# A change to a kernel

A Trainium2 kernel in raw Bass. Each change is traced through the code before it is run; then its result is given, and at the end why.

## The inputs

From the reference program:

~~~python
kernel_name = 'mk_dlrm_tower_d1_rec_r8_e823e0'
~~~

The reference program's inputs, by name, type and shape:

~~~text
r_dense_features: float32 [512, 128]
ids: int32 [512, 26]
tbl_0: float32 [12500, 128]
tbl_1: float32 [1250, 128]
tbl_2: float32 [125000, 128]
tbl_3: float32 [1000, 128]
tbl_4: float32 [12500, 128]
tbl_5: float32 [1250, 128]
tbl_6: float32 [1250, 128]
tbl_7: float32 [1000, 128]
tbl_8: float32 [12500, 128]
tbl_9: float32 [1000, 128]
tbl_10: float32 [1250, 128]
tbl_11: float32 [12500, 128]
tbl_12: float32 [1250, 128]
tbl_13: float32 [1250, 128]
tbl_14: float32 [1000, 128]
tbl_15: float32 [1000, 128]
tbl_16: float32 [1250, 128]
tbl_17: float32 [12500, 128]
tbl_18: float32 [1250, 128]
tbl_19: float32 [1250, 128]
tbl_20: float32 [12500, 128]
tbl_21: float32 [12500, 128]
tbl_22: float32 [1000, 128]
tbl_23: float32 [1000, 128]
tbl_24: float32 [1250, 128]
tbl_25: float32 [1250, 128]
W_top1: float32 [607, 512]
b_top1: float32 [512]
W_top2: float32 [512, 256]
b_top2: float32 [256]
W_top3: float32 [256, 1]
~~~

## The kernel

This version passes the check below.

~~~python
import concourse.bass as bass
from concourse import mybir
from concourse.alu_op_type import AluOpType as ALU
from contextlib import ExitStack
P = 128
BATCH, F, D = 512, 26, 128
H1, H2 = 512, 256
TILES = BATCH // P
TABLE_ROWS = [12500, 1250, 125000, 1000, 12500, 1250, 1250, 1000, 12500, 1000, 1250, 12500, 1250,
              1250, 1000, 1000, 1250, 12500, 1250, 1250, 12500, 12500, 1000, 1000, 1250, 1250]
ROWS = 1000
LOOKUPS = 6
ONEHOT = [f for f in range(F) if TABLE_ROWS[f] == ROWS][:LOOKUPS]
LATE_TILE = 2
GATHERED = [f for f in range(F) if f not in ONEHOT]
SLOT_FEATURE = [None] + ONEHOT + GATHERED
LATE_SLOT = len(ONEHOT)
SLOTS = len(SLOT_FEATURE)
WIDTH = 32
FIRST_GATHERED = 1 + len(ONEHOT)
FULL = ROWS // P
REST = ROWS - FULL * P
CHUNKS = FULL + 1
SPANS = [(slice(0, FULL), P), (FULL, REST)]
PARTS = 3
TABLE_SLOTS = 3
WARM_UP = 8
GROUP = 4
def groups_of(tile):
    slots = list(range(FIRST_GATHERED if tile >= LATE_TILE else LATE_SLOT, SLOTS))
    out, end = [], []
    if tile == TILES - 1:
        end = [[slots.pop()]]
    while slots:
        n = GROUP - (len(slots) % GROUP > 0)
        out.append(slots[:n])
        del slots[:n]
    return out + end
GROUPS = [groups_of(c) for c in range(TILES)]
def lookup_columns(t):
    return slice(LATE_TILE * P if 1 + t == LATE_SLOT else 0, BATCH)
QUAD = 4
QUADS = P // QUAD
UNIT = 4
UNITS = QUADS // UNIT
MOVING = SLOTS - 1
CUTS = [(0, 1, 1), (1, 3, 4), (4, 3, 7), (7, 3, 10), (10, 4, 14), (14, 4, 18), (18, 4, 22), (22, 4, 26)]
CUT_CELL = [sum(n * w for _, n, w in CUTS[:cut]) for cut in range(len(CUTS) + 1)]
CHUNKS_OF_PAIRS = CUT_CELL[-1] // P
HIGH_CUTS, LOW_CUTS = [7, 6, 5], [4, 3, 2, 1, 0]
HIGH = CUTS[HIGH_CUTS[-1]][0]
def pair_row_places():
    def source(i, j):
        a, b = SLOT_FEATURE[i], SLOT_FEATURE[j]
        if a is None:
            return D + b
        a, b = min(a, b), max(a, b)
        return D + F + a * (F - 1) - a * (a - 1) // 2 + (b - a - 1)
    return [(CUT_CELL[cut] + (jj - first) * width + i, source(i, jj + 1))
            for cut, (first, n, width) in enumerate(CUTS)
            for jj in range(first, first + n) for i in range(jj + 1)]
def schedule():
    last = len(ONEHOT) - 1
    group = [[("group", c, g) for g in range(len(GROUPS[c]))] for c in range(TILES)]
    dots = [[("dots", c, u) for u in range(UNITS)] for c in range(TILES)]
    prepare = [("prepare", t, 0) for t in range(len(ONEHOT))]
    onehot = [("onehot", t, 0) for t in range(len(ONEHOT))]
    out = [prepare[0], prepare[1]]
    early = list(group[0])
    for t in range(last):
        out.append(onehot[t])
        if t + 2 < last:
            out.append(prepare[t + 2])
        if t == 0:
            out.append(("dense", 0, 0))
        else:
            out += early[:1]
            del early[:1]
        if t == 3:
            out.append(("fold", 0, 0))
    out += early
    for c in range(TILES):
        pack, pairs, hidden1, hidden2, score = (
            [(step, c, 0)] for step in ("pack", "pairs", "hidden1", "hidden2", "score"))
        scored = [("score", c - 1, 0)] if c else []
        out += dots[c]
        if c == TILES - 1:
            out += [("hidden1_dense", c, 0)] + pack + scored + pairs + hidden1 + hidden2 + score
            break
        g = group[c + 1]
        late = [onehot[last]] if c == LATE_TILE - 1 else []
        if c == TILES - 2:
            out += pack + scored + g[0:1] + late + pairs + g[1:3] + hidden1 + g[3:4] + hidden2 + g[4:]
        elif c:
            out += pack + scored + g[0:3] + pairs + g[3:4]
            if c == LATE_TILE - 2:
                out.append(prepare[last])
            out += hidden1 + g[4:] + late + hidden2
        else:
            out += pack + g[0:4] + pairs + g[4:5]
            if c == LATE_TILE - 2:
                out.append(prepare[last])
            out += hidden1 + g[5:] + hidden2
    return out
SCHEDULE = schedule()
LAST_TILE = TILES - 1
FEATURE_ITEMS = [s for s in SCHEDULE if s[0] in ("onehot", "group")]
def is_early_lookup(item):
    return item[0] == "onehot" and lookup_columns(item[1]).start == 0
RING = 3
RING_ITEMS = [s for s in FEATURE_ITEMS if not is_early_lookup(s)]
EARLY_LOOKUPS = [s for s in FEATURE_ITEMS if is_early_lookup(s)]
def evacuator(item):
    kind, c, g = item
    if kind == "onehot" or c == 0 and kind == "group":
        return "scalar"
    return "vector" if g % 2 else "scalar"
def evacuations(items):
    return {who: sum(evacuator(x) == who for x in items) for who in ("vector", "scalar")}
def last_user(item):
    line = EARLY_LOOKUPS if item in EARLY_LOOKUPS else RING_ITEMS
    n = line.index(item) - RING
    if n < 0:
        return None
    who = evacuator(line[n])
    return who, evacuations(FEATURE_ITEMS[:FEATURE_ITEMS.index(line[n]) + 1])[who]
def before(item):
    return evacuations([x for x in SCHEDULE[:SCHEDULE.index(item)] if x in FEATURE_ITEMS])
def dlrm_tower(nc, ids_dram, dense_dram, onehot_ids_dram, tables, w1_dram, w2_dram, small_dram, out):
    F32, BF16, F16, I32 = mybir.dt.float32, mybir.dt.bfloat16, mybir.dt.float16, mybir.dt.int32
    ACT = mybir.ActivationFunctionType
    ctx = ExitStack()
    with ctx:
        def sb(name, shape, dt):
            return ctx.enter_context(nc.sbuf_tensor(name, shape, dt))
        def sem(name):
            return ctx.enter_context(nc.semaphore(name))
        nt = len(ONEHOT)
        ids = sb("ids", [P, TILES * F], I32)
        gathered = sb("gathered", [P, TILES, SLOTS - LATE_SLOT, D], F32)
        ident = sb("ident", [P, P], F32)
        row_id = sb("row_id", [P, CHUNKS], F32)
        id_words = sb("id_words", [P, 2, BATCH], I32)
        id_half = sb("id_half", [P, 2, BATCH], F16)
        table = sb("table", [P, TABLE_SLOTS, CHUNKS, D], F32)
        rest = sb("rest", [P, 2, CHUNKS, D], F32)
        low = sb("low", [P, 2, CHUNKS, D], BF16)
        hot = sb("hot", [P, 2, CHUNKS, BATCH], BF16)
        feat = sb("feat", [P, BATCH, WIDTH], F32)
        dense_t = sb("dense_t", [P, BATCH], F32)
        dots = sb("dots", [P, 2, MOVING, QUADS], F32)
        turned = sb("turned", [P, MOVING, WIDTH], F32)
        packed = sb("packed", [P, CHUNKS_OF_PAIRS * P], F32)
        pairs = sb("pairs", [P, 2, CHUNKS_OF_PAIRS, P], F32)
        h1 = sb("h1", [P, H1 // P, BATCH], F32)
        h2 = sb("h2", [P, H2 // P, BATCH], F32)
        w1 = sb("w1", [P, CHUNKS_OF_PAIRS + 2, H1], F32)
        w1_dense = sb("w1_dense", [P, H1], F32)
        w2 = sb("w2", [P, H1 // P, H2], F32)
        small = sb("small", [P, 8], F32)
        y = sb("y", [1, BATCH], F32)
        ring = [ctx.enter_context(nc.psum_tensor(f"ring{i}", [P, 512], F32)) for i in range(RING)]
        dot_banks = [ctx.enter_context(nc.psum_tensor(f"dots{i}", [P, 512], F32)) for i in range(RING)]
        bank_a = ctx.enter_context(nc.psum_tensor("bank_a", [P, 512], F32))
        bank_b = ctx.enter_context(nc.psum_tensor("bank_b", [P, 512], F32))
        ids_in, dense_in, small_in, w1_in, w2_in = (sem(n) for n in (
            "ids_in", "dense_in", "small_in", "w1_in", "w2_in"))
        ident_made, rows_made, ident_zero = sem("ident_made"), sem("rows_made"), sem("ident_zero")
        id_words_in = [sem(f"id_words_in{i}") for i in range(2)]
        id_half_made = sem("id_half_made")
        hot_made = sem("hot_made")
        table_in = [sem(f"table_in{i}") for i in range(TABLE_SLOTS)]
        rest_made, low_made = sem("rest_made"), sem("low_made")
        gather_in = [[sem(f"gather_in{c}_{g}") for g in range(len(GROUPS[c]))] for c in range(TILES)]
        ring_full, lookup_full = sem("ring_full"), sem("lookup_full")
        feat_put = {"vector": sem("feat_put_vector"), "scalar": sem("feat_put_scalar")}
        pads_zero, dense_put = sem("pads_zero"), sem("dense_put")
        dots_full = sem("dots_full")
        dots_put = {"vector": sem("dots_put_vector"), "scalar": sem("dots_put_scalar")}
        turned_made = sem("turned_made")
        packed_put = {"vector": sem("packed_put_vector"), "scalar": sem("packed_put_scalar")}
        w1_dense_made = sem("w1_dense_made")
        STAGES = ("pairs", "hidden1", "hidden2")
        a_full = {s: sem(f"{s}_a_full") for s in STAGES}
        b_full = {s: sem(f"{s}_b_full") for s in STAGES}
        a_put = {s: sem(f"{s}_a_put") for s in STAGES}
        b_put = {s: sem(f"{s}_b_put") for s in STAGES}
        score_full, score_put, stored = sem("score_full"), sem("score_put"), sem("stored")
        block = ctx.enter_context(nc.Block())
        @block.sync
        def _(sp):
            sp.dma_start(ids[:, :], ids_dram).then_inc(ids_in, 16)
            def load_ids(t):
                if t >= 2:
                    sp.wait_ge(id_half_made, t - 1)
                sp.dma_start(id_words[:, t % 2, :],
                             onehot_ids_dram[t:t + 1, :].broadcast_to([P, BATCH])).then_inc(id_words_in[t % 2], 16)
            def load_table(t):
                if t >= TABLE_SLOTS:
                    sp.wait_ge(rest_made, t - TABLE_SLOTS + 1)
                    sp.wait_ge(lookup_full, t - TABLE_SLOTS + 1)
                src = tables[ONEHOT[t]]
                sp.dma_start(table[:, t % TABLE_SLOTS, 0:FULL, :],
                             src[0:FULL * P, :].rearrange("(p n) d -> p n d", n=FULL)).then_inc(table_in[t % TABLE_SLOTS], 16)
                sp.dma_start(table[0:REST, t % TABLE_SLOTS, FULL, :], src[FULL * P:ROWS, :]).then_inc(table_in[t % TABLE_SLOTS], 16)
            load_ids(0)
            load_table(0)
            sp.dma_start(dense_t[:, :], dense_dram).then_inc(dense_in, 16)
            load_ids(1)
            load_table(1)
            load_ids(2)
            load_table(2)
            sp.dma_start(w1[:, :, :], w1_dram).then_inc(w1_in, 16)
            for t in range(3, nt):
                load_ids(t)
                load_table(t)
            sp.dma_start(small[:, :], small_dram).then_inc(small_in, 16)
            sp.dma_start(w2[:, :, :], w2_dram.rearrange("(k p) n -> p k n", p=P)).then_inc(w2_in, 16)
            sp.wait_ge(score_put, TILES)
            sp.dma_start(out, y[0:1, :]).then_inc(stored, 16)
            sp.wait_ge(stored, 16)
        @block.gpsimd
        def _(pool):
            nc.gpsimd.memset(ident[:, :], 0.0).then_inc(ident_zero, 1)
            pool.wait_ge(ident_zero, 1)
            nc.gpsimd.affine_select(out=ident[:, :], in_=ident[:, :], compare_op=ALU.not_equal, fill=1.0,
                                    base=0, pattern=[[-1, P]], channel_multiplier=1).then_inc(ident_made, 1)
            nc.gpsimd.iota(row_id[:, 0:FULL], pattern=[[1, FULL]], base=0, channel_multiplier=FULL,
                           allow_small_or_imprecise_dtypes=True).then_inc(rows_made, 1)
            nc.gpsimd.iota(row_id[:, FULL:CHUNKS], pattern=[[1, 1]], base=FULL * P, channel_multiplier=1,
                           allow_small_or_imprecise_dtypes=True).then_inc(rows_made, 1)
            pool.wait_ge(ids_in, 16)
            for c in range(TILES):
                for g, slots in enumerate(GROUPS[c]):
                    for s in slots:
                        f = SLOT_FEATURE[s]
                        nc.gpsimd.indirect_dma_start(
                            out=gathered[:, c, s - LATE_SLOT, :], out_offset=None, in_=tables[f],
                            in_offset=bass.IndirectOffsetOnAxis(ap=ids[:, c * F + f:c * F + f + 1], axis=0),
                        ).then_inc(gather_in[c][g], 16)
        def top_half(words):
            if len(words.shape) == 3:
                return words.bitcast(BF16).rearrange("p n (d half) -> p n d half", half=2)[:, :, :, 1]
            return words.bitcast(BF16).rearrange("p (d half) -> p d half", half=2)[:, :, 1]
        def feature_bank(item):
            if item in EARLY_LOOKUPS:
                n = EARLY_LOOKUPS.index(item)
                return dot_banks[n % RING], lookup_full, n + 1
            n = RING_ITEMS.index(item)
            return ring[n % RING], ring_full, n + 1
        def hidden_banks(c):
            return (bank_a, bank_b) if c < LAST_TILE else (ring[0], ring[1])
        def score_bank(c):
            return {LAST_TILE - 1: ring[2], LAST_TILE: ring[1]}.get(c, bank_b)
        def put_features(engine, copy, item):
            kind, c, g = item
            bank, full, count = feature_bank(item)
            engine.wait_ge(full, count)
            if kind == "onehot":
                cols = lookup_columns(c)
                last = copy(feat[:, cols, 1 + c].rearrange("p (c q k) -> p c k q", q=QUADS, k=QUAD),
                            bank[:, cols].rearrange("p (c k q) -> p c k q", k=QUAD, q=QUADS))
            else:
                s, w = GROUPS[c][g][0], len(GROUPS[c][g])
                last = copy(feat[:, c * P:(c + 1) * P, s:s + w].rearrange("p (q k) s -> p k q s", k=QUAD),
                            bank[:, 0:w * P].rearrange("p (s k q) -> p k q s", s=w, k=QUAD))
            last.then_inc(feat_put[evacuator(item)], 1)
        def put_dots(engine, copy, c, u, quarters, who):
            n = c * UNITS + u
            engine.wait_ge(dots_full, n + 1)
            if c >= 2 and u == 0:
                engine.wait_ge(turned_made, 2 * (c - 1))
            src = dot_banks[n % RING][:, :].rearrange("p (q m) -> p q m", q=UNIT)
            for k in quarters:
                part = slice(WIDTH * k, WIDTH * (k + 1))
                last = copy(dots[part, c % 2, 0:MOVING, UNIT * u:UNIT * (u + 1)],
                            src[part, :, k * MOVING:(k + 1) * MOVING].rearrange("p q m -> p m q"))
            last.then_inc(dots_put[who], 1)
        def pack(engine, copy, c, cuts, who):
            if c:
                engine.wait_ge(b_full["pairs"], c)
            for cut in cuts:
                first, n, width = CUTS[cut]
                cells = packed[:, CUT_CELL[cut]:CUT_CELL[cut + 1]].rearrange("p (j i) -> p j i", i=width)
                copy(cells, turned[:, first:first + n, 0:width]).then_inc(packed_put[who], 1)
        @block.scalar
        def _(act):
            def relu(dst, src, bias):
                return nc.scalar.activation(dst, src, ACT.Relu, bias=bias)
            for item in SCHEDULE:
                kind, c, g = item
                if kind == "prepare":
                    act.wait_ge(id_words_in[c % 2], 16 * (c // 2 + 1))
                    if c >= 2:
                        act.wait_ge(hot_made, CHUNKS * (c - 1))
                    nc.scalar.copy(id_half[:, c % 2, :], id_words[:, c % 2, :]).then_inc(id_half_made, 1)
                elif kind == "dense":
                    act.wait_ge(dense_in, 16)
                    nc.scalar.copy(feat[:, :, 0].rearrange("p (c q k) -> p c k q", q=QUADS, k=QUAD),
                                   dense_t[:, :].rearrange("p (c k q) -> p c k q", k=QUAD, q=QUADS)).then_inc(dense_put, 1)
                elif item in FEATURE_ITEMS and evacuator(item) == "scalar":
                    put_features(act, nc.scalar.copy, item)
                elif kind == "dots":
                    put_dots(act, nc.scalar.copy, c, g, (0, 1), "scalar")
                elif kind == "pack":
                    act.wait_ge(turned_made, 2 * c + 1)
                    pack(act, nc.scalar.copy, c, HIGH_CUTS, "scalar")
                elif kind == "pairs":
                    act.wait_ge(a_full["pairs"], c + 1)
                    nc.scalar.copy(pairs[:, c % 2, 2, :], bank_a[:, 0:P]).then_inc(a_put["pairs"], 1)
                elif kind == "hidden1":
                    act.wait_ge(a_full["hidden1"], c + 1)
                    act.wait_ge(small_in, 16)
                    for n in range(2):
                        last = relu(h1[:, n, c * P:(c + 1) * P], hidden_banks(c)[0][:, n * P:(n + 1) * P], small[:, n:n + 1])
                    last.then_inc(a_put["hidden1"], 1)
        @block.vector
        def _(dve):
            def relu(dst, src, bias):
                return nc.vector.tensor_scalar(dst, src, bias, 0.0, ALU.add, ALU.max)
            nc.vector.memset(feat[:, :, SLOTS:WIDTH], 0.0).then_inc(pads_zero, 1)
            for item in SCHEDULE:
                kind, c, g = item
                if kind == "prepare":
                    dve.wait_ge(id_half_made, c + 1)
                    if c == 0:
                        dve.wait_ge(rows_made, 2)
                    if c >= 2:
                        dve.wait_ge(lookup_full, c - 1)
                    cols = lookup_columns(c)
                    for n in range(CHUNKS):
                        k = P if n < FULL else REST
                        nc.vector.tensor_scalar(hot[0:k, c % 2, n, cols], id_half[0:k, c % 2, cols],
                                                row_id[0:k, n:n + 1], None, ALU.is_equal).then_inc(hot_made, 1)
                    dve.wait_ge(table_in[c % TABLE_SLOTS], 32 * (c // TABLE_SLOTS + 1))
                    for n, k in SPANS:
                        last = nc.vector.tensor_tensor(rest[0:k, c % 2, n, :], table[0:k, c % TABLE_SLOTS, n, :],
                                                       top_half(table[0:k, c % TABLE_SLOTS, n, :]), ALU.subtract)
                    last.then_inc(rest_made, 1)
                    dve.wait_ge(rest_made, c + 1)
                    for n, k in SPANS:
                        last = nc.vector.tensor_tensor(low[0:k, c % 2, n, :], rest[0:k, c % 2, n, :],
                                                       top_half(rest[0:k, c % 2, n, :]), ALU.subtract)
                    last.then_inc(low_made, 1)
                elif item in FEATURE_ITEMS and evacuator(item) == "vector":
                    put_features(dve, nc.vector.tensor_copy, item)
                elif kind == "dots":
                    put_dots(dve, nc.vector.tensor_copy, c, g, (2, 3), "vector")
                elif kind == "fold":
                    dve.wait_ge(w1_in, 16)
                    nc.vector.tensor_tensor(w1_dense[:, :], w1[:, CHUNKS_OF_PAIRS, :], w1[:, CHUNKS_OF_PAIRS + 1, :],
                                            ALU.add).then_inc(w1_dense_made, 1)
                elif kind == "pack":
                    dve.wait_ge(dots_put["scalar"], (c + 1) * UNITS)
                    dve.wait_ge(dots_put["vector"], (c + 1) * UNITS)
                    if c:
                        dve.wait_ge(packed_put["scalar"], c * len(HIGH_CUTS))
                        dve.wait_ge(packed_put["vector"], c * len(LOW_CUTS))
                    for part in (slice(HIGH, MOVING), slice(0, HIGH)):
                        nc.vector.transpose(turned[:, part, :], dots[:, c % 2, part, :]).then_inc(turned_made, 1)
                    dve.wait_ge(turned_made, 2 * c + 2)
                    pack(dve, nc.vector.tensor_copy, c, LOW_CUTS, "vector")
                elif kind == "pairs":
                    dve.wait_ge(b_full["pairs"], c + 1)
                    nc.vector.tensor_copy(pairs[:, c % 2, 0:2, :],
                                          bank_b[:, 0:2 * P].rearrange("p (n b) -> p n b", n=2)).then_inc(b_put["pairs"], 1)
                elif kind == "hidden1":
                    dve.wait_ge(b_full["hidden1"], c + 1)
                    dve.wait_ge(small_in, 16)
                    for n in range(2):
                        last = relu(h1[:, 2 + n, c * P:(c + 1) * P], hidden_banks(c)[1][:, n * P:(n + 1) * P],
                                    small[:, 2 + n:3 + n])
                    last.then_inc(b_put["hidden1"], 1)
                elif kind == "hidden2":
                    dve.wait_ge(a_full["hidden2"], c + 1)
                    for m in range(H2 // P):
                        last = relu(h2[:, m, c * P:(c + 1) * P], hidden_banks(c)[0][:, m * P:(m + 1) * P],
                                    small[:, 4 + m:5 + m])
                    last.then_inc(a_put["hidden2"], 1)
                elif kind == "score":
                    dve.wait_ge(score_full, c + 1)
                    nc.vector.tensor_copy(y[0:1, c * P:(c + 1) * P], score_bank(c)[0:1, 0:P]).then_inc(score_put, 1)
        @block.tensor
        def _(pe):
            def first_layer(c, n, dense_part, pairs_part):
                dst = hidden_banks(c)[n // 2][:, (n % 2) * P:(n % 2 + 1) * P]
                ns = slice(n * P, (n + 1) * P)
                if dense_part:
                    last = nc.tensor.matmul(dst, w1_dense[:, ns], dense_t[:, c * P:(c + 1) * P],
                                            start=pairs_part or n % 2 == 0, stop=False, skip_group_check=True)
                if pairs_part:
                    for chunk in range(CHUNKS_OF_PAIRS):
                        last = nc.tensor.matmul(dst, w1[:, chunk, ns], pairs[:, c % 2, chunk, :], start=False,
                                                stop=(chunk == CHUNKS_OF_PAIRS - 1), skip_group_check=True)
                return last
            pe.wait_ge(ident_made, 1)
            for _ in range(WARM_UP):
                nc.tensor.matmul(bank_a[:, 0:P], ident[:, :], ident[:, :], start=True, stop=True)
            for item in SCHEDULE:
                kind, c, g = item
                cols = slice(c * P, (c + 1) * P)
                if item in FEATURE_ITEMS:
                    bank, full, _ = feature_bank(item)
                    free = last_user(item)
                    if free:
                        pe.wait_ge(feat_put[free[0]], free[1])
                if kind == "onehot":
                    pe.wait_ge(table_in[c % TABLE_SLOTS], 32 * (c // TABLE_SLOTS + 1))
                    cols = lookup_columns(c)
                    for part in range(PARTS):
                        if part == 1:
                            pe.wait_ge(rest_made, c + 1)
                        if part == 2:
                            pe.wait_ge(low_made, c + 1)
                        for n in range(CHUNKS):
                            k = P if n < FULL else REST
                            if part == 0:
                                pe.wait_ge(hot_made, CHUNKS * c + n + 1)
                                weights = top_half(table[0:k, c % TABLE_SLOTS, n, :])
                            elif part == 1:
                                weights = top_half(rest[0:k, c % 2, n, :])
                            else:
                                weights = low[0:k, c % 2, n, :]
                            last = nc.tensor.matmul(bank[:, cols], weights, hot[0:k, c % 2, n, cols],
                                                    start=(part == 0 and n == 0),
                                                    stop=(part == PARTS - 1 and n == CHUNKS - 1))
                    last.then_inc(full, 1)
                elif kind == "group":
                    pe.wait_ge(gather_in[c][g], 16 * len(GROUPS[c][g]))
                    for n, s in enumerate(GROUPS[c][g]):
                        last = nc.tensor.transpose(bank[:, n * P:(n + 1) * P], gathered[:, c, s - LATE_SLOT, :],
                                                   ident[:, :])
                    last.then_inc(full, 1)
                elif kind == "dots":
                    n = c * UNITS + g
                    if g == 0:
                        for who, count in before(item).items():
                            if count:
                                pe.wait_ge(feat_put[who], count)
                        if c == 0:
                            pe.wait_ge(pads_zero, 1)
                            pe.wait_ge(dense_put, 1)
                    if n >= RING:
                        pe.wait_ge(dots_put["scalar"], n - RING + 1)
                        pe.wait_ge(dots_put["vector"], n - RING + 1)
                    for q in range(UNIT):
                        b = c * P + (g * UNIT + q) * QUAD
                        still = feat[:, b:b + QUAD, :].rearrange("p b s -> p (b s)")
                        last = nc.tensor.matmul(dot_banks[n % RING][:, q * P:q * P + QUAD * MOVING], still,
                                                feat[:, b:b + QUAD, 1:SLOTS], start=True, stop=True)
                    last.then_inc(dots_full, 1)
                elif kind == "pairs":
                    if c:
                        pe.wait_ge(a_put["hidden2"], c)
                    pe.wait_ge(packed_put["scalar"], len(HIGH_CUTS) * (c + 1))
                    nc.tensor.transpose(bank_a[:, 0:P], packed[:, 2 * P:3 * P], ident[:, :]).then_inc(a_full["pairs"], 1)
                    if c == LAST_TILE:
                        pe.wait_ge(b_put["hidden1"], c)
                    elif c:
                        pe.wait_ge(score_put, c)
                    nc.tensor.transpose(bank_b[:, P:2 * P], packed[:, P:2 * P], ident[:, :])
                    pe.wait_ge(packed_put["vector"], len(LOW_CUTS) * (c + 1))
                    nc.tensor.transpose(bank_b[:, 0:P], packed[:, 0:P], ident[:, :]).then_inc(b_full["pairs"], 1)
                elif kind == "hidden1_dense":
                    for n in range(H1 // P):
                        first_layer(c, n, True, False)
                elif kind == "hidden1":
                    if c == 0:
                        pe.wait_ge(w1_dense_made, 1)
                    pe.wait_ge(a_put["pairs"], c + 1)
                    pe.wait_ge(b_put["pairs"], c + 1)
                    for n in range(H1 // P):
                        last = first_layer(c, n, c < LAST_TILE, True)
                        if n == 1:
                            last.then_inc(a_full["hidden1"], 1)
                    last.then_inc(b_full["hidden1"], 1)
                elif kind == "hidden2":
                    if c == 0:
                        pe.wait_ge(w2_in, 16)
                    for half, put in enumerate((a_put, b_put)):
                        pe.wait_ge(put["hidden1"], c + 1)
                        for m in range(H2 // P):
                            for n in (2 * half, 2 * half + 1):
                                last = nc.tensor.matmul(hidden_banks(c)[0][:, m * P:(m + 1) * P],
                                                        w2[:, n, m * P:(m + 1) * P], h1[:, n, cols],
                                                        start=(m == 0 and n == 0), stop=(n == H1 // P - 1),
                                                        skip_group_check=True)
                    last.then_inc(a_full["hidden2"], 1)
                elif kind == "score":
                    pe.wait_ge(a_put["hidden2"], c + 1)
                    for m in range(H2 // P):
                        last = nc.tensor.matmul(score_bank(c)[0:1, 0:P], small[:, 6 + m:7 + m], h2[:, m, cols],
                                                start=(m == 0), stop=(m == H2 // P - 1))
                    last.then_inc(score_full, 1)
def kernel(**inputs):
    import numpy as np
    import concourse.bacc as bacc
    from concourse.bass_utils import run_bass_kernel_spmd as run
    x = {name: np.asarray(a) for name, a in inputs.items()}
    w1 = x["W_top1"]
    w1_tiles = np.zeros((P, CHUNKS_OF_PAIRS + 2, H1), w1.dtype)
    for cell, row in pair_row_places():
        w1_tiles[cell % P, cell // P] = w1[row]
    w1_tiles[:, CHUNKS_OF_PAIRS] = w1[0:D]
    w1_tiles[:, CHUNKS_OF_PAIRS + 1] = w1[w1.shape[0] - D:]
    small = np.concatenate([x["b_top1"].reshape(-1, P).T, x["b_top2"].reshape(-1, P).T,
                            x["W_top3"].reshape(-1, P).T], axis=1)
    arrays = {
        "ids": x["ids"].reshape(TILES, P, F).transpose(1, 0, 2).reshape(P, TILES * F),
        "dense": x["r_dense_features"].T,
        "onehot_ids": x["ids"].T[ONEHOT],
        "w1": w1_tiles, "w2": x["W_top2"], "small": small,
    }
    arrays.update({f"tbl_{f}": x[f"tbl_{f}"] for f in range(F)})
    arrays = {name: np.ascontiguousarray(a) for name, a in arrays.items()}
    nc = bacc.Bacc("TRN2", target_bir_lowering=False, num_devices=1)
    ap = {name: nc.dram_tensor("in_" + name, a.shape, mybir.dt.from_np(a.dtype), kind="ExternalInput").ap()
          for name, a in arrays.items()}
    out = nc.dram_tensor("scores", (BATCH, 1), mybir.dt.float32, kind="ExternalOutput").ap()
    dlrm_tower(nc, ap["ids"], ap["dense"], ap["onehot_ids"], [ap[f"tbl_{f}"] for f in range(F)],
               ap["w1"], ap["w2"], ap["small"], out.rearrange("b o -> o b"))
    result = run(nc, [{"in_" + name: a for name, a in arrays.items()}], core_ids=[0])
    return result.results[0]["scores"]
~~~

## The check

Each version is built for the chip and then run in the instruction-level simulator with its race detector on. The run must end, and the outputs must be finite and agree with the reference within bounds. A version can fail by a data race, a semaphore race, a deadlock, NaN or inf, wrong values, a read of memory that it has not written, or a refusal by the build. The simulator fills memory that was never written with NaN and refuses most reads of bytes that still belong to an earlier tile.

## Change 1, to the kernel above

~~~diff
--- before.py
+++ after.py
@@ -9,9 +9,9 @@
 TABLE_ROWS = [12500, 1250, 125000, 1000, 12500, 1250, 1250, 1000, 12500, 1000, 1250, 12500, 1250,
               1250, 1000, 1000, 1250, 12500, 1250, 1250, 12500, 12500, 1000, 1000, 1250, 1250]
 ROWS = 1000
-LOOKUPS = 6
+LOOKUPS = 7
 ONEHOT = [f for f in range(F) if TABLE_ROWS[f] == ROWS][:LOOKUPS]
-LATE_TILE = 2
+LATE_TILE = 3
 GATHERED = [f for f in range(F) if f not in ONEHOT]
 SLOT_FEATURE = [None] + ONEHOT + GATHERED
 LATE_SLOT = len(ONEHOT)
~~~

### Trace

1. Diff, in order.
   - `LOOKUPS = 7`: touches `ONEHOT`, `GATHERED`, `SLOT_FEATURE`, `LATE_SLOT`, `gathered`, the `prepare`/`onehot` items, and the slots of `id_words`, `id_half`, `table`, `rest`, `low`, `hot`, with their semaphores.
   - `LATE_TILE = 3`: touches `groups_of`, `lookup_columns`, the place of the last prepare and lookup, and the ring order.

2. Shapes. Entries equal to 1000 stand at 3, 7, 9, 14, 15, 22, 23, exactly seven. `LATE_SLOT` = 7, `SLOTS` = 27 still, and `FIRST_GATHERED` = 8. Tiles 0-2 take slots 7..26 (20): five groups of 4. Tile 3 takes 8..26, pops 26, and 18 slots give 3,3,4,4,4 plus [26]: six groups. `gathered` has 20 slots and its last index is 26-7 = 19. It shrinks, and the gather semaphores fall from 23 to 21. Space closes.

3. Does the schedule contain every item once? `last` = 6. The loop runs t = 0..5, emits prepares 2..5 (`t + 2 < last`), and pops groups (0,0)..(0,4) at t = 1..5. `c == LATE_TILE - 2` is c = 1, whose `elif c:` branch appends `prepare[last]`. `late` is filled at c = 2, and the `TILES - 2` branch does use `late`. With five groups, c = 0 has `g[5:]` empty; c = 1 emits g[0:3], g[3], g[4]. Tile 3's six groups go out as g[0], g[1:3], g[3], g[4:]. Nothing is lost or doubled.

4. Is feature slot 7 complete? `lookup_columns(6)` is 384:512. Tiles 0-2 get slot 7 from their first group; tile 3 gets it from `onehot` 6 through `feat[:, cols, 1 + c]`. The rearrangement has c = 1, q = 32, k = 4, matching 128 columns on both sides. The matmul writes `bank[:, 384:512]` and only those columns are read. No gap.

5. Can id loads overrun? `load_ids(6)` waits `id_half_made` >= 5, so ids 4 have left slot 0. ACT waits `id_words_in[0]` for 16*4 = 64 (loads 0,2,4,6) and `hot_made` >= 40, which covers prepare 4's reads of `id_half` slot 0. Each earlier load is confirmed by ACT before the next, so a mixed count cannot pass the wait.

6. Table slot 0 now has a third occupant. `load_table(6)` waits `rest_made` >= 4 and `lookup_full` >= 4: DVE and PE are both done with table 3. Both waits follow that table's `table_in[0]` >= 64. Users of table 6 wait 32*3 = 96. Two DMAs of one load share the semaphore, but only the full count is awaited. Middle trip: t = 4 waits 2 and 2, releasing table 1. Closed.

7. `hot`, `rest`, `low` slot 0 at prepare 6: DVE waits `lookup_full` >= 5, the fifth early lookup (t = 4), before writing. Early lookups now are t = 0..5, so the count reaches 6. PE then waits `hot_made` >= 48+n+1, `rest_made` >= 7 and `low_made` >= 7. The final `hot_made` is 56. Every count is attainable.

8. Is there a cycle? SP reaches `small` and `w2` after load 6, whose waits concern prepare 4 and lookup 3, both before dots 0. `hidden1` of tile 0 therefore is not awaited by SP. Prepare 5 follows lookup 3 and needs `lookup_full` >= 4: met. Prepare 6 at c = 1 needs only earlier work. All engines walk one order.

9. Dot banks: six lookups use banks 0,1,2,0,1,2. Lookups 3, 4, 5 wait for the evacuation three back. Lookup 5 now leaves bank 2, which dots 2 overwrites without its own RING wait. At dots 0 PE waits `before(item)` on scalar: 6 lookups + 5 groups = 11, which includes lookup 5's `feat_put`. Closed.

10. Ring: 21 groups plus lookup 6 give 22 items, so group (3,5) moves from ring[2] to ring[0], the bank that `hidden1_dense` of tile 3 writes. Is it evacuated? Dots (3,0) comes first and waits the full vector and scalar counts, so all three ring banks are free. `ring_full` and `feature_bank` count the same list, and lookup 6 is counted there rather than in `lookup_full`. `score_bank(2)` = ring[2] is safe by the same wait.

11. Values: `pair_row_places` follows the new `SLOT_FEATURE`, sorting a and b, and `onehot_ids` uses the same `ONEHOT`. Table 23 has 1000 rows, so ids up to 999 fit fp16 exactly; three bf16 parts carry the fp32 value. Late writes touch `feat` columns 384:512 while tile 2 reads 256:384: disjoint. Bank_a and bank_b keep their order of stages.

12. No fault found. The riskiest new access is the third use of table slot 0, closed by `sp.wait_ge(lookup_full, t - TABLE_SLOTS + 1)` with its `rest_made` twin; next is the shifted ring[0], closed by the `before(item)` wait. A pass is forecast.

Verdict before the run: it passes the check (chance of passing: 95 in 100).

### Result

The version passed the check.

## Why change 1 passed

A near version read memory that it had not written, or went out of bounds:

~~~text
RuntimeError: Attempt to read data for sbuf tensor feat (id: 16) accessed memory that's partially uninitialized
~~~

From that version to this one:

~~~diff
--- before.py
+++ after.py
@@ -10,7 +10,7 @@
               1250, 1000, 1000, 1250, 12500, 1250, 1250, 12500, 12500, 1000, 1000, 1250, 1250]
 ROWS = 1000
-LOOKUPS = 6
+LOOKUPS = 7
 ONEHOT = [f for f in range(F) if TABLE_ROWS[f] == ROWS][:LOOKUPS]
-LATE_TILE = 0
+LATE_TILE = 3
 GATHERED = [f for f in range(F) if f not in ONEHOT]
 SLOT_FEATURE = [None] + ONEHOT + GATHERED
~~~

The easiest place to break is feature slot 7 of `feat`. `groups_of` gives it to gathers while `tile < LATE_TILE`, and `lookup_columns(6)` gives columns 384:512 to the last lookup. `schedule()` must still issue that lookup. Its early loop stops at `for t in range(last)`, so only `c == LATE_TILE - 2` adds `prepare[last]` and only `late = [onehot[last]] if c == LATE_TILE - 1 else []` adds the lookup. With 3 these fire at c = 1 and c = 2. Both branches use what they get, so tile 3's slot is written before dots (3,0), whose `before(item)` wait covers it.

The near version has `LOOKUPS = 6` and `LATE_TILE = 0`. Every tile's groups then start at `FIRST_GATHERED` = 7, leaving slot 6 to `onehot[5]`. The conditions need c = -2 and c = -1, which never occur, so neither item is issued. Nothing writes `feat[:, :, 6]`, and the dots matmuls read `feat[:, b:b + QUAD, :]`. The message names `feat` as "partially uninitialized"; it does not name the slot, so slot 6 is the likely reading, from the code.

The rule comes from the code and the message: each slot of each tile needs an issued writer before the dots read it. The third use of table slot 0 is ordered by the `rest_made` and `lookup_full` waits.

On a chip. No chip run of this version is shown, and a pass in the simulator leaves that open.

The trace in hindsight. The forecast was right. Steps 3 and 4 decided it: the last prepare and lookup are emitted at c = 1 and c = 2, and slot 7 is filled by gathers in tiles 0-2 and by the lookup in tile 3. Step 8 has one false sentence, "All engines walk one order": only the scalar, vector and tensor blocks iterate `SCHEDULE`, while sync runs its own load list and gpsimd loops over `GROUPS`. The no-cycle finding stands, since the step traced sync's waits for load 6 and the gathers wait only on `ids_in`. The recounts hold: 21 gather semaphores, 22 ring items, 11 scalar evacuations before dots (0,0), and 56 for `hot_made`. The pass settles, in the simulator, the doubts over the shifted ring bank and the reused table slot. No step rested on left-out lines.

To carry over. When a constant moves the tile at which one producer hands over to another, check that the schedule's equality tests on that constant still fire for a real tile, and that every slot of every tile has an issued writer.
